# A change to a kernel

A Trainium2 kernel in raw Bass. Each change is traced through the code before it is run; then its result is given, and at the end why.

## The inputs

From the reference program:

~~~python
kernel_name = 'mk_adj_seq_d1_adj_r2_9c2efb'
~~~

The reference program's inputs, by name, type and shape:

~~~text
x: float32 [128, 64, 128]
adj: float32 [128, 64, 64]
L0_gnn_We1: float32 [256, 128]
L0_gnn_be1: float32 [128]
L0_gnn_ge: float32 [128]
L0_gnn_bge: float32 [128]
L0_gnn_We2: float32 [128, 128]
L0_gnn_be2: float32 [128]
L0_gnn_Wn1: float32 [256, 128]
L0_gnn_bn1: float32 [128]
L0_gnn_gn: float32 [128]
L0_gnn_bgn: float32 [128]
L0_gnn_Wn2: float32 [128, 128]
L0_gnn_bn2: float32 [128]
~~~

## The kernel

This version passes the check below.

~~~python
from contextlib import ExitStack
import numpy as np
import concourse.bass as bass
from concourse import mybir
F32 = mybir.dt.float32
F32R = mybir.dt.float32r
I32 = mybir.dt.int32
ALU = mybir.AluOpType
ACT = mybir.ActivationFunctionType
AXX = mybir.AxisListType.X
B, N, D = 128, 64, 128
PAIRS = B // 2
QUADS = PAIRS // 2
EPS = 1e-5
UNITS = 16
TILES = 8
K_B, K_A, K_S = 0, 64, 96
K_ROWS = 114
SLOT = 32
GS = 132
ROUNDS, ROUND = 4, 4
U_RING = 3
Z_RING = 8
X_RING = 5
NEWTON_C = (0.5 ** (1 / 3), 1.0, 2.0)
R_SCALE = 16.0
RSQRT_MAGIC = 0x5F3759DF - 2 ** 23 / 3
XT, XN, XW = 0, 128, 256
XCOLS = 320
W_A, W_B, BE1_R, GE_R, BGE_R, BE1_C, GE_C = 0, 128, 256, 384, 512, 640, 641
W1_COLS = 642
WN_A, WN_B, WE2T, BE2_BC, BN1_R, BN2_R, WN2, GN_C, BGN_C = 0, 128, 256, 384, 512, 640, 768, 896, 897
W2_COLS = 898
C_ID, C_MASK, C_ONES, C_ROWS = 0, 128, 384, 512
CONST_COLS = 528
class Quad:
    def __init__(self, c):
        self.c = c
    def __add__(self, d):
        return Quad(self.c + d)
    def __sub__(self, d):
        return Quad(self.c - d)
    def exists(self):
        return 0 <= self.c < QUADS
    def ring(self, n):
        return self.c % n
    def count(self, each=1):
        return (self.c + 1) * each
    def slot_count(self, n, each=16):
        return (self.c // n + 1) * each
    def unit(self, u):
        return self.c * UNITS + u
    def unit_count(self, u):
        return self.unit(u) + 1
    def round_count(self, r):
        return self.c * ROUNDS + r + 1
def schedule(iteration):
    for c in range(QUADS + 2):
        iteration(Quad(c))
def build(nc, xw, w1_in, w2_in, const_in, select_in, out):
    ctx = ExitStack()
    with ctx:
        def sb(name, shape, dt=F32):
            return ctx.enter_context(nc.sbuf_tensor(name, shape, dt))
        def pb(name, shape):
            return ctx.enter_context(nc.psum_tensor(name, shape, F32))
        def sem(name):
            return ctx.enter_context(nc.semaphore(name))
        def dram(name, shape):
            return nc.dram_tensor(name, shape, F32, kind="Internal").ap()
        store_ab = dram("store_ab", (QUADS, 2, 2, 2, 128, D))
        store_s = dram("store_s", (QUADS, 2, 4, 128, N))
        store_r = dram("store_r", (QUADS, 4, 128, 32))
        w1 = sb("w1", [128, W1_COLS])
        w2 = sb("w2", [128, W2_COLS])
        const = sb("const", [128, CONST_COLS])
        select = sb("select", [128, 16 * N])
        ident = const[:, C_ID:C_ID + 128]
        mask = const[:, C_MASK:C_MASK + 256].rearrange("q (t p) -> q t p", p=4)
        ones_a = const[:, C_ONES:C_ONES + N]
        ones_b = const[:, C_ONES + N:C_ONES + 2 * N]
        rowmask = const[:, C_ROWS:C_ROWS + 16].rearrange("q (m t) -> q m t", m=4)
        be1_r, ge_r, bge_r = (w1[:, o:o + D] for o in (BE1_R, GE_R, BGE_R))
        bn1_r, bn2_r = (w2[:, o:o + D] for o in (BN1_R, BN2_R))
        wn1 = w2[:, WN_A:WN_A + 2 * D].rearrange("q (m f) -> q m f", m=2)
        mean = sb("mean", [128, 6])
        w1c = sb("w1c", [128, 2, D])
        w_h = sb("w_h", [128, D])
        be1c_col = sb("be1c_col", [128, 1])
        be1c_r = sb("be1c_r", [128, D])
        bge_s = sb("bge_s", [128, D])
        bias_hl = sb("bias_hl", [128, 4, D], F32R)
        gconst = sb("gconst", [128, 4, D])
        grow = sb("grow", [128, 2, D])
        wc = sb("wc", [128, D])
        v_r = sb("v_r", [128, D])
        eps = sb("eps", [128, 2])
        minus_half = sb("minus_half", [128, 2])
        newton_c = sb("newton_c", [128, 3])
        warm = sb("warm", [128, 2])
        zero = sb("zero", [128, 1])
        xin = sb("xin", [128, X_RING, 2, XCOLS])
        ab = sb("ab", [128, 2, 2, D])
        ab_hl = sb("ab_hl", [128, 2, 2, 2, D], F32R)
        abT = sb("abT", [128, 2, 256])
        abG = sb("abG", [128, 2, 256])
        ge_c = sb("ge_c", [128, 2])
        sq = sb("sq", [128, 2, 256])
        ve = sb("ve", [128, 2, N])
        y = sb("y", [128, 2, N])
        nt = sb("nt", [128, 2, 2, N])
        std = sb("std", [128, 2, N])
        s_hl = sb("s_hl", [128, 2, 4, N], F32R)
        r = sb("r", [128, 32, 2, 2])
        rT = sb("rT", [128, 4, 32])
        xb = sb("xb", [128, 2, 2, D])
        vb = sb("vb", [128, 2, D])
        gmov = [sb(f"gmov{n}", [128, 4, 4 * D], F32R) for n in range(2)]
        lsta = [sb(f"lsta{n}", [128, 2, 16 * N], F32R) for n in range(2)]
        rwa = [sb(f"rwa{n}", [128, 4, 32]) for n in range(2)]
        wsel = [sb(f"wsel{n}", [128, UNITS * TILES, SLOT]) for n in range(2)]
        z = sb("z", [128, Z_RING, TILES, D])
        g = sb("g", [128, Z_RING, TILES, GS])
        ms = sb("ms", [128, 2, GS])
        mT = sb("mT", [128, 2, 128])
        hpre = sb("hpre", [128, 2, D])
        hsq = sb("hsq", [128, 2, D])
        var = sb("var", [128, 2])
        vpe = sb("vpe", [128, 2])
        rstd = sb("rstd", [128, 2])
        n1 = sb("n1", [128, 2, D])
        g2T = sb("g2T", [128, 2, 128])
        outs = sb("outs", [128, 2, 2, D])
        up = [pb(f"up{n}", [128, TILES, D]) for n in range(U_RING)]
        msg = pb("msg", [128, 512])
        p = pb("p", [128, 512])
        up_flat = [u[:].rearrange("q t f -> q (t f)") for u in up]
        first_ab = [up_flat[2][:, 0:512], up_flat[1][:, 0:512]]
        first_v, first_r = up_flat[2][:, 512:512 + 2 * N], up_flat[2][:, 768:768 + 128]
        w1_loaded, w2_loaded = sem("w1_loaded"), sem("w2_loaded")
        const_loaded, select_loaded = sem("const_loaded"), sem("select_loaded")
        x_in = [sem(f"x_in{n}") for n in range(X_RING)]
        ab_stored, s_stored, r_stored = sem("ab_stored"), sem("s_stored"), sem("r_stored")
        g_in = [sem(f"g_in{n}") for n in range(2)]
        l_in = [sem(f"l_in{n}") for n in range(2)]
        r_in = [sem(f"r_in{n}") for n in range(2)]
        out_stored = [sem(f"out_stored{n}") for n in range(2)]
        centred, gmov_const, lsta_const = sem("centred"), sem("gmov_const"), sem("lsta_const")
        gconst_done = sem("gconst_done")
        fold_in, fold_full, fold_done = sem("fold_in"), sem("fold_full"), sem("fold_done")
        pool_const, ones_done = sem("pool_const"), sem("ones_done")
        zero_done, wsel_zero = sem("zero_done"), sem("wsel_zero")
        s_first, g_first, g_second = sem("s_first"), sem("g_first"), sem("g_second")
        abT_full, abT_done, sq_done = sem("abT_full"), sem("abT_done"), sem("sq_done")
        abG_done, ge_done = sem("abG_done"), sem("ge_done")
        ab_full, ab_done, hi_done, lo_done = sem("ab_full"), sem("ab_done"), sem("hi_done"), sem("lo_done")
        v_full, ve_done, y_done = sem("v_full"), sem("ve_done"), sem("y_done")
        r_done, std_done, s_hi_done, s_done = sem("r_done"), sem("std_done"), sem("s_hi_done"), sem("s_done")
        rT_full, rT_done = sem("rT_full"), sem("rT_done")
        wsel_done, xb_done, vb_done = sem("wsel_done"), sem("xb_done"), sem("vb_done")
        u_full, z_done, g_done, sum_done = sem("u_full"), sem("z_done"), sem("g_done"), sem("sum_done")
        ms_done = [sem(f"ms_done{n}") for n in range(2)]
        mT_full, mT_done = sem("mT_full"), sem("mT_done")
        h_full, h_read, var_done = sem("h_full"), sem("h_read"), sem("var_done")
        rstd_done, n1_done, n1T_full, g2_done = sem("rstd_done"), sem("n1_done"), sem("n1T_full"), sem("g2_done")
        y_full, out_done = sem("y_full"), sem("out_done")
        dve_step, pool_step = sem("dve_step"), sem("pool_step")
        newton_step, pool_vb, pool_rstd = sem("newton_step"), sem("pool_vb"), sem("pool_rstd")
        out_v = out.rearrange("(k pair par) i f -> k (par i) pair f", pair=2, par=2)
        block = ctx.enter_context(nc.Block())
        @block.sync
        def _(sp):
            def load_x(k):
                if k.c >= X_RING:
                    sp.wait_ge(h_full, (k - X_RING).count())
                    sp.wait_ge(xb_done, (k - X_RING).count())
                sp.dma_start(xin[:, k.ring(X_RING)].rearrange("q a c -> q (a c)"), xw[k.c]).then_inc(x_in[k.ring(X_RING)], 16)
            def store_products(k):
                sp.wait_ge(lo_done, k.count())
                sp.dma_start(store_ab[k.c].rearrange("a m l q f -> q (a m l) f"),
                             ab_hl[:].bitcast(F32).rearrange("q a m l f -> q (a m l) f")).then_inc(ab_stored, 16)
            def load_g(k, pair):
                if k.c >= 1:
                    sp.wait_ge(z_done, (k - 1).unit_count(8 * pair + 7))
                if pair == 0:
                    sp.wait_ge(ab_stored, k.count(16))
                gv = gmov[pair][:].bitcast(F32)
                src = store_ab[k.c][pair, 1].rearrange("l (jl ph) f -> (l jl) ph f", ph=4)
                sp.dma_start(gv[K_B:K_A].rearrange("q ph (t f) -> q ph t f", t=4),
                             src.unsqueeze(2).to_broadcast([64, 4, 4, D])).then_inc(g_in[pair], 16)
                src = store_ab[k.c][pair, 0].rearrange("l (r p) f -> (l r) (p f)", p=8)
                sp.dma_start(gv[K_A:K_S].rearrange("q (h par) x -> q h (par x)", h=2),
                             src.unsqueeze(1).to_broadcast([32, 2, 8 * D])).then_inc(g_in[pair], 16)
            def store_std(k):
                sp.wait_ge(s_done, k.count())
                sp.dma_start(store_s[k.c].rearrange("a c q j -> q (a c) j"),
                             s_hl[:].bitcast(F32).rearrange("q a c j -> q (a c) j")).then_inc(s_stored, 16)
            def load_first_g(h, signal):
                gv = gmov[0][:].bitcast(F32)
                src = store_ab[0][0, 1].rearrange("l (jl ph) f -> (l jl) ph f", ph=4)
                for ph in (2 * h, 2 * h + 1):
                    sp.dma_start(gv[K_B:K_A, ph].rearrange("q (t f) -> q t f", t=4),
                                 src[:, ph].unsqueeze(1).to_broadcast([64, 4, D])).then_inc(signal, 16)
                src = store_ab[0][0, 0].rearrange("l (r p) f -> (l r) (p f)", p=8)
                sp.dma_start(gv[K_A:K_S].rearrange("q (h par) x -> q h (par x)", h=2)[:, h], src).then_inc(signal, 16)
            def load_s(k, pair):
                if pair == 0 and k.c or pair == 1 and k.c == 0:
                    sp.wait_ge(s_stored, k.count(16))
                lv = lsta[pair][:].bitcast(F32)
                sv = store_s[k.c][pair].rearrange("c (par i) j -> c par (i j)", par=2)
                for par in range(2):
                    sp.dma_start(lv[K_S:K_S + 16, par],
                                 sv[:, par].rearrange("c (tl x) -> c tl x", tl=4)).then_inc(l_in[pair], 16)
            def store_rT(k):
                sp.wait_ge(rT_done, k.count())
                sp.dma_start(store_r[k.c].rearrange("p q e -> q p e"), rT[:]).then_inc(r_stored, 16)
            def load_r(k):
                sp.wait_ge(r_stored, k.count(16))
                sp.dma_start(rwa[k.ring(2)][:].rearrange("q s e -> q (s e)"),
                             store_r[k.c].rearrange("p (jl s) e -> (p jl) (s e)", s=4)).then_inc(r_in[k.ring(2)], 16)
            def store_out(k):
                sp.wait_ge(out_done, k.count())
                sp.dma_start(out_v[k.c], outs[:, k.ring(2)]).then_inc(out_stored[k.ring(2)], 16)
            sp.dma_start(w1[:], w1_in).then_inc(w1_loaded, 16)
            load_x(Quad(0))
            sp.dma_start(const[:], const_in).then_inc(const_loaded, 16)
            sp.dma_start(select[:], select_in).then_inc(select_loaded, 16)
            load_x(Quad(1))
            sp.dma_start(w2[:], w2_in).then_inc(w2_loaded, 16)
            load_x(Quad(2))
            store_products(Quad(0))
            sp.wait_ge(ab_stored, 16)
            load_first_g(0, g_first)
            load_r(Quad(0))
            sp.wait_ge(lsta_const, 1)
            sp.wait_ge(s_first, 16)
            load_s(Quad(0), 0)
            load_first_g(1, g_second)
            sp.wait_ge(lsta_const, 2)
            store_products(Quad(1))
            def iteration(k):
                if k.exists():
                    load_g(k, 1)
                    load_s(k, 1)
                if (k + 3).exists():
                    load_x(k + 3)
                if (k + 1).exists():
                    store_std(k + 1)
                if (k - 2).exists():
                    store_out(k - 2)
                if (k + 1).exists():
                    load_g(k + 1, 0)
                    load_s(k + 1, 0)
                    store_rT(k + 1)
                    load_r(k + 1)
                if (k + 2).exists():
                    store_products(k + 2)
            schedule(iteration)
            for n in range(2):
                sp.wait_ge(out_stored[n], QUADS // 2 * 16)
        @block.gpsimd
        def _(pool):
            def squares(k):
                pool.wait_ge(abT_done, k.count())
                if (k - 1).exists():
                    pool.wait_ge(v_full, (k - 1).count())
                nc.gpsimd.tensor_tensor(sq[:], abT[:], abT[:], ALU.mult).then_inc(sq_done, 1)
            def split(k):
                pool.wait_ge(ab_done, k.c)
                if (k - 1).exists():
                    pool.wait_ge(ab_stored, (k - 1).count(16))
                nc.gpsimd.tensor_copy(ab_hl[:, :, :, 0], ab[:]).then_inc(hi_done, 1)
                pool.wait_ge(hi_done, k.count())
                nc.gpsimd.tensor_tensor(ab_hl[:, :, :, 1], ab[:], ab_hl[:, :, :, 0].bitcast(F32),
                                        ALU.subtract).then_inc(lo_done, 1)
            def newton(k):
                pool.wait_ge(y_done, k.count())
                done = 0
                def step(ins):
                    nonlocal done
                    done += 1
                    ins.then_inc(newton_step, 1)
                    pool.wait_ge(newton_step, (k - 2).count(11) + done)
                for n in range(3):
                    step(nc.gpsimd.tensor_tensor(nt[:, 0], y[:], y[:], ALU.mult))
                    step(nc.gpsimd.tensor_tensor(nt[:, 1], nt[:, 0], ve[:], ALU.mult))
                    step(nc.gpsimd.tensor_tensor(nt[:, 0], newton_c[:, n:n + 1].unsqueeze(2).to_broadcast([128, 2, N]), nt[:, 1],
                                                 ALU.subtract))
                    if n < 2:
                        step(nc.gpsimd.tensor_tensor(y[:], y[:], nt[:, 0], ALU.mult))
                pool.wait_ge(rT_full, (k - 1).count())
                nc.gpsimd.tensor_tensor(r[:].rearrange("q jl a h -> q a jl h"),
                                        y[:].rearrange("q a (jl h) -> q a jl h", h=2),
                                        nt[:, 0].rearrange("q a (jl h) -> q a jl h", h=2), ALU.mult).then_inc(r_done, 1)
            def deviations(k):
                pool.wait_ge(r_done, k.count())
                if (k - 1).exists():
                    pool.wait_ge(s_stored, (k - 1).count(16))
                if k.c == 1:
                    pool.wait_ge(s_first, 16)
                v = ve[:].rearrange("q a (jl h) -> q a jl h", h=2)
                rv = r[:].rearrange("q jl a h -> q a jl h")
                nc.gpsimd.tensor_tensor(std[:].rearrange("q a (jl h) -> q a jl h", h=2), v, rv, ALU.mult).then_inc(std_done, 1)
                for c in range(2):
                    last = nc.gpsimd.tensor_tensor(s_hl[:, :, c].rearrange("q a (jl h) -> q a jl h", h=2), v, rv, ALU.mult)
                last.then_inc(s_hi_done, 1)
                pool.wait_ge(std_done, k.count())
                pool.wait_ge(s_hi_done, k.count())
                nc.gpsimd.tensor_tensor(s_hl[:, :, 2:4], std[:].unsqueeze(2).to_broadcast([128, 2, 2, N]),
                                        s_hl[:, :, 0:2].bitcast(F32), ALU.subtract).then_inc(s_done, 1)
            def select_weights(k):
                pool.wait_ge(x_in[k.ring(X_RING)], k.slot_count(X_RING))
                if (k - 2).exists():
                    pool.wait_ge(sum_done, (k - 2).round_count(3))
                w = xin[:, k.ring(X_RING), :, XW:XW + 64]
                nc.gpsimd.tensor_tensor(wsel[k.ring(2)][:, :, 0:4].rearrange("q (a t) p -> q a t p", a=2),
                                        w.unsqueeze(3).to_broadcast([128, 2, 64, 4]),
                                        mask.unsqueeze(1).to_broadcast([128, 2, 64, 4]), ALU.mult).then_inc(wsel_done, 1)
            def node_bias(k):
                pool.wait_ge(ms_done[1], k.count())
                if (k - 1).exists():
                    pool.wait_ge(h_read, (k - 1).count())
                nc.gpsimd.tensor_tensor(vb[:], v_r[:].unsqueeze(1).to_broadcast([128, 2, D]),
                                        ms[:, :, D:D + 1].to_broadcast([128, 2, D]), ALU.mult).then_inc(pool_vb, 1)
                pool.wait_ge(pool_vb, k.count())
                nc.gpsimd.tensor_tensor(vb[:], vb[:], bn1_r.unsqueeze(1).to_broadcast([128, 2, D]),
                                        ALU.add).then_inc(vb_done, 1)
            def residual(k):
                if (k - 2).exists():
                    pool.wait_ge(out_done, (k - 2).count())
                nc.gpsimd.tensor_tensor(xb[:, k.ring(2)], xin[:, k.ring(X_RING), :, XN:XN + D],
                                        bn2_r.unsqueeze(1).to_broadcast([128, 2, D]), ALU.add).then_inc(xb_done, 1)
            def normalise(k):
                pool.wait_ge(var_done, k.count())
                nc.gpsimd.tensor_tensor(vpe[:], var[:], eps[:], ALU.add).then_inc(pool_rstd, 1)
                pool.wait_ge(pool_rstd, k.count())
                nc.gpsimd.tensor_tensor(rstd[:], vpe[:], minus_half[:], ALU.pow).then_inc(rstd_done, 1)
                pool.wait_ge(rstd_done, k.count())
                if (k - 1).exists():
                    pool.wait_ge(n1T_full, (k - 1).count())
                nc.gpsimd.tensor_tensor(n1[:], hpre[:], rstd[:].unsqueeze(2).to_broadcast([128, 2, D]),
                                        ALU.mult).then_inc(n1_done, 1)
            nc.gpsimd.memset(zero[:], 0.0).then_inc(zero_done, 1)
            nc.gpsimd.memset(wsel[0][:], 0.0).then_inc(pool_const, 1)
            nc.gpsimd.memset(eps[:], EPS).then_inc(pool_const, 1)
            nc.gpsimd.memset(minus_half[:], -0.5).then_inc(pool_const, 1)
            for n, c in enumerate(NEWTON_C):
                nc.gpsimd.memset(newton_c[:, n:n + 1], 3 * c * c).then_inc(pool_const, 1)
            nc.gpsimd.memset(g[:, :, :, D:D + 1], 1.0).then_inc(ones_done, 1)
            pool.wait_ge(pool_const, 6)
            pool.wait_ge(const_loaded, 16)
            pool.wait_ge(gconst_done, 1)
            squares(Quad(1))
            select_weights(Quad(0))
            split(Quad(1))
            pool.wait_ge(w2_loaded, 16)
            pool.wait_ge(wsel_zero, 1)
            def iteration(k):
                if (k + 1).exists():
                    newton(k + 1)
                    deviations(k + 1)
                    select_weights(k + 1)
                if (k - 1).exists():
                    if k.c == 1:
                        pool.wait_ge(fold_done, 1)
                    node_bias(k - 1)
                if (k + 2).exists():
                    squares(k + 2)
                if (k - 1).exists():
                    residual(k - 1)
                    normalise(k - 1)
                if (k + 2).exists():
                    split(k + 2)
            schedule(iteration)
        @block.scalar
        def _(act):
            def copy_abT(k):
                act.wait_ge(abT_full, k.count())
                if (k - 1).exists():
                    act.wait_ge(v_full, (k - 1).count())
                    act.wait_ge(sq_done, (k - 1).count())
                nc.scalar.activation(abT[:, 0], p[:, 0:256], ACT.Identity, bias=be1c_col[:])
                nc.scalar.copy(abT[:, 1], p[:, 256:512]).then_inc(abT_done, 1)
            def scaled_abT(k):
                nc.scalar.activation(abG[:, 0].rearrange("q (a i r) -> q a r i", a=2, r=8),
                                     p[:, 0:256].rearrange("q (a r i) -> q a r i", a=2, r=8),
                                     ACT.Identity, scale=ge_c[:, 0:1])
                nc.scalar.activation(abG[:, 1].rearrange("q (a j par) -> q a par j", a=2, par=2),
                                     p[:, 256:512].rearrange("q (a par j) -> q a par j", a=2, par=2),
                                     ACT.Identity, scale=ge_c[:, 1:2]).then_inc(abG_done, 1)
            def copy_ab(k, src):
                act.wait_ge(ab_full, k.count())
                act.wait_ge(lo_done, (k - 1).count())
                nc.scalar.copy(ab[:].rearrange("q a m f -> q (a m f)"), src).then_inc(ab_done, 1)
            def copy_rT(k):
                act.wait_ge(rT_full, k.count())
                if (k - 1).exists():
                    act.wait_ge(r_stored, (k - 1).count(16))
                src = (p[:, 256:384] if k.c else first_r).rearrange("q (pt tq p) -> q p tq pt", pt=8, tq=4)
                nc.scalar.copy(rT[:].rearrange("q p (tq pt) -> q p tq pt", tq=4), src).then_inc(rT_done, 1)
            def copy_messages(k, pair):
                act.wait_ge(sum_done, k.round_count(2 * pair + 1))
                if (k - 1).exists():
                    act.wait_ge(mT_full, (k - 1).count())
                    act.wait_ge(vb_done, (k - 1).count())
                nc.scalar.copy(ms[:, pair, 0:D + 1], msg[:, 0:D + 1]).then_inc(ms_done[pair], 1)
            def copy_mT(k):
                act.wait_ge(mT_full, k.count())
                if (k - 1).exists():
                    act.wait_ge(h_full, (k - 1).count())
                nc.scalar.copy(mT[:].rearrange("q a f -> q (a f)"), p[:, 0:256]).then_inc(mT_done, 1)
            def node_gelu(k):
                act.wait_ge(n1T_full, k.count())
                if (k - 1).exists():
                    act.wait_ge(y_full, (k - 1).count())
                nc.scalar.activation(g2T[:].rearrange("q a f -> q (a f)"), p[:, 0:256], ACT.Gelu,
                                     bias=w2[:, BGN_C:BGN_C + 1], scale=w2[:, GN_C:GN_C + 1]).then_inc(g2_done, 1)
            def node_variance(k):
                act.wait_ge(h_read, k.count())
                if (k - 1).exists():
                    act.wait_ge(pool_rstd, (k - 1).count())
                for a in range(2):
                    last = nc.scalar.activation(hsq[:, a], hpre[:, a], ACT.Square, scale=D ** -0.5,
                                                accum_out=var[:, a:a + 1])
                last.then_inc(var_done, 1)
            def edge_gelu(k, u):
                act.wait_ge(z_done, k.unit_count(u))
                slot = u % Z_RING
                nc.scalar.activation(g[:, slot, :, 0:D], z[:, slot], ACT.Gelu).then_inc(g_done, 1)
            def lsta_constants(n):
                nc.scalar.copy(lsta[n][:], select[:].unsqueeze(1).to_broadcast([128, 2, 16 * N])).then_inc(lsta_const, 1)
            def gmov_constants(n):
                nc.scalar.copy(gmov[n][K_S:128], gconst[K_S:128].rearrange("q t f -> q (t f)").unsqueeze(1)
                               .to_broadcast([32, 4, 4 * D])).then_inc(gmov_const, 1)
            act.wait_ge(zero_done, 1)
            nc.scalar.activation(warm[:, 0:1], zero[:], ACT.Gelu)
            nc.scalar.copy(wsel[1][:].rearrange("q t s -> q (t s)"),
                           zero[:].to_broadcast([128, UNITS * TILES * SLOT])).then_inc(wsel_zero, 1)
            act.wait_ge(centred, 1)
            copy_abT(Quad(0))
            act.wait_ge(ge_done, 1)
            scaled_abT(Quad(0))
            act.wait_ge(ab_full, 1)
            nc.scalar.copy(ab_hl[:, :, :, 0], first_ab[0].rearrange("q (a m f) -> q a m f", a=2, m=2)).then_inc(hi_done, 1)
            act.wait_ge(select_loaded, 16)
            lsta_constants(0)
            copy_abT(Quad(1))
            scaled_abT(Quad(1))
            copy_rT(Quad(0))
            act.wait_ge(rT_done, 1)
            nc.scalar.dma_start(store_r[0].rearrange("p q e -> q p e"), rT[:]).then_inc(r_stored, 16)
            act.wait_ge(s_done, 1)
            for a, signal in enumerate((s_first, s_stored)):
                nc.scalar.dma_start(store_s[0][a].rearrange("c q j -> q c j"),
                                    s_hl[:, a].bitcast(F32)).then_inc(signal, 16)
            copy_ab(Quad(1), first_ab[1])
            act.wait_ge(gconst_done, 1)
            gmov_constants(0)
            lsta_constants(1)
            gmov_constants(1)
            act.wait_ge(w2_loaded, 16)
            def iteration(k):
                for u in range(UNITS):
                    if u == 7:
                        if (k + 1).exists():
                            act.wait_ge(rT_full, (k + 1).count())
                        if (k - 1).exists():
                            copy_mT(k - 1)
                        if (k + 1).exists():
                            copy_rT(k + 1)
                    if u == 15 and (k - 1).exists():
                        node_gelu(k - 1)
                    if k.exists():
                        if u == 0 and k.c == 0:
                            act.wait_ge(ones_done, 1)
                        edge_gelu(k, u)
                    if u == 0 and (k + 2).exists():
                        copy_abT(k + 2)
                    if u == 1 and (k + 2).exists():
                        scaled_abT(k + 2)
                    if u == 3 and (k - 1).exists():
                        copy_messages(k - 1, 1)
                    if u == 10 and (k - 1).exists():
                        node_variance(k - 1)
                    if u == 10 and k.exists():
                        copy_messages(k, 0)
                    if u == 11 and (k + 2).exists():
                        copy_ab(k + 2, p[:])
            schedule(iteration)
        @block.vector
        def _(dve):
            steps = [0]
            def link(ins):
                steps[0] += 1
                ins.then_inc(dve_step, 1)
                dve.wait_ge(dve_step, steps[0])
            def variance(k):
                dve.wait_ge(v_full, k.count())
                if (k - 1).exists():
                    dve.wait_ge(s_done, (k - 1).count())
                nc.vector.tensor_scalar(ve[:].rearrange("q a j -> q (a j)"), p[:, 256:256 + 2 * N] if k.c else first_v, 0.0, EPS,
                                        ALU.max, ALU.add).then_inc(ve_done, 1)
            def first_guess(k):
                dve.wait_ge(ve_done, k.count())
                nc.vector.tensor_scalar(y[:].bitcast(I32), ve[:].bitcast(I32), -0.5, float(RSQRT_MAGIC), ALU.mult,
                                        ALU.add).then_inc(y_done, 1)
            def first_newton():
                dve.wait_ge(y_done, 1)
                for n, c in enumerate(NEWTON_C):
                    link(nc.vector.scalar_tensor_tensor(out=nt[:, 0], in0=y[:], scalar=-1.0, in1=y[:],
                                                        op0=ALU.mult, op1=ALU.mult))
                    link(nc.vector.tensor_tensor(nt[:, 1], nt[:, 0], ve[:], ALU.mult))
                    if n < 2:
                        link(nc.vector.scalar_tensor_tensor(out=y[:], in0=nt[:, 1], scalar=3 * c * c, in1=y[:],
                                                            op0=ALU.add, op1=ALU.mult))
                    else:
                        for a in range(2):
                            last = nc.vector.scalar_tensor_tensor(
                                out=r[:, :, a],
                                in0=nt[:, 1, a].rearrange("q (jl h) -> q jl h", h=2), scalar=3 * c * c,
                                in1=y[:, a].rearrange("q (jl h) -> q jl h", h=2), op0=ALU.add, op1=ALU.mult)
                        last.then_inc(r_done, 1)
            def first_squares():
                dve.wait_ge(abT_done, 1)
                nc.vector.tensor_tensor(sq[:], abT[:], abT[:], ALU.mult).then_inc(sq_done, 1)
            def first_low_parts():
                dve.wait_ge(hi_done, 1)
                nc.vector.tensor_tensor(ab_hl[:, :, :, 1], first_ab[0].rearrange("q (a m f) -> q a m f", a=2, m=2),
                                        ab_hl[:, :, :, 0].bitcast(F32), ALU.subtract).then_inc(lo_done, 1)
            def first_deviations():
                dve.wait_ge(r_done, 1)
                v = ve[:].rearrange("q a (jl h) -> q a jl h", h=2)
                rv = r[:].rearrange("q jl a h -> q a jl h")
                nc.vector.tensor_tensor(std[:].rearrange("q a (jl h) -> q a jl h", h=2), v, rv, ALU.mult).then_inc(std_done, 1)
                for c in range(2):
                    last = nc.vector.tensor_tensor(s_hl[:, :, c].rearrange("q a (jl h) -> q a jl h", h=2), v, rv, ALU.mult)
                last.then_inc(s_hi_done, 1)
                dve.wait_ge(std_done, 1)
                dve.wait_ge(s_hi_done, 1)
                nc.vector.tensor_tensor(s_hl[:, :, 2:4], std[:].unsqueeze(2).to_broadcast([128, 2, 2, N]),
                                        s_hl[:, :, 0:2].bitcast(F32), ALU.subtract).then_inc(s_done, 1)
            def node_sum(k):
                dve.wait_ge(h_full, k.count())
                dve.wait_ge(vb_done, k.count())
                if (k - 1).exists():
                    dve.wait_ge(n1_done, (k - 1).count())
                nc.vector.tensor_tensor(hpre[:].rearrange("q a f -> q (a f)"), p[:, 0:256],
                                        vb[:].rearrange("q a f -> q (a f)"), ALU.add).then_inc(h_read, 1)
            def finish(k):
                dve.wait_ge(y_full, k.count())
                dve.wait_ge(xb_done, k.count())
                if (k - 2).exists():
                    dve.wait_ge(out_stored[k.ring(2)], (k - 2).slot_count(2))
                nc.vector.tensor_tensor(outs[:, k.ring(2)].rearrange("q a f -> q (a f)"), p[:, 0:256],
                                        xb[:, k.ring(2)].rearrange("q a f -> q (a f)"), ALU.add).then_inc(out_done, 1)
            def scale(k, u):
                dve.wait_ge(u_full, k.unit_count(u))
                if u == 0:
                    dve.wait_ge(r_in[k.ring(2)], k.slot_count(2))
                s, tq = divmod(u, 4)
                rv = rwa[k.ring(2)][:, s, TILES * tq:TILES * (tq + 1)]
                nc.vector.tensor_tensor(z[:, u % Z_RING], up[k.unit(u) % U_RING][:],
                                        rv.unsqueeze(2).to_broadcast([128, TILES, D]), ALU.mult).then_inc(z_done, 1)
            dve.wait_ge(w1_loaded, 16)
            w1v = w1[:, W_A:W_A + 2 * D].rearrange("q (m f) -> q m f", m=2)
            nc.vector.reduce_sum(mean[:, 0:2], w1v, axis=AXX)
            link(nc.vector.reduce_sum(mean[:, 2:3], be1_r, axis=AXX))
            link(nc.vector.tensor_scalar(mean[:, 0:3], mean[:, 0:3], 1.0 / D, None, ALU.mult))
            nc.vector.tensor_scalar(be1c_col[:], w1[:, BE1_C:BE1_C + 1], mean[:, 2:3], None, ALU.subtract)
            nc.vector.tensor_scalar(w1c[:, 0], w1v[:, 0], mean[:, 0:1], None, ALU.subtract)
            nc.vector.tensor_scalar(w1c[:, 1], w1v[:, 1], mean[:, 1:2], 1.0 / 64, ALU.subtract, ALU.mult).then_inc(centred, 1)
            nc.vector.tensor_scalar(ge_c[:, 0:1], w1[:, GE_C:GE_C + 1], 1 / R_SCALE, None, ALU.mult)
            nc.vector.tensor_scalar(ge_c[:, 1:2], w1[:, GE_C:GE_C + 1], 64 / R_SCALE, None, ALU.mult).then_inc(ge_done, 1)
            nc.vector.tensor_scalar(bge_s[:], bge_r, 1 / R_SCALE ** 2, None, ALU.mult)
            link(nc.vector.tensor_scalar(be1c_r[:], be1_r, mean[:, 2:3], None, ALU.subtract))
            link(nc.vector.scalar_tensor_tensor(out=be1c_r[:], in0=be1c_r[:], scalar=1 / R_SCALE, in1=ge_r,
                                                op0=ALU.mult, op1=ALU.mult))
            sources = ((0, bge_s[:]), (2, be1c_r[:]))
            for m, src in sources:
                last = nc.vector.tensor_copy(bias_hl[:, m], src)
            link(last)
            for m, src in sources:
                last = nc.vector.tensor_tensor(bias_hl[:, m + 1], src, bias_hl[:, m].bitcast(F32), ALU.subtract)
            link(last)
            dve.wait_ge(const_loaded, 16)
            q = slice(K_S, 128)
            bias = [bias_hl[q, m].bitcast(F32) for m in range(4)]
            link(nc.vector.tensor_scalar(grow[q, 0], bias[2], rowmask[q, 2, 0:1], None, ALU.mult))
            link(nc.vector.scalar_tensor_tensor(out=grow[q, 1], in0=bias[3], scalar=rowmask[q, 3, 0:1],
                                                in1=grow[q, 0], op0=ALU.mult, op1=ALU.add))
            first_squares()
            first_low_parts()
            variance(Quad(0))
            first_guess(Quad(0))
            first_newton()
            first_deviations()
            for tl in range(4):
                last = nc.vector.scalar_tensor_tensor(out=gconst[q, tl], in0=bias[0], scalar=rowmask[q, 0, tl:tl + 1],
                                                      in1=grow[q, 1], op0=ALU.mult, op1=ALU.add)
            link(last)
            for tl in range(4):
                last = nc.vector.scalar_tensor_tensor(out=gconst[q, tl], in0=bias[1], scalar=rowmask[q, 1, tl:tl + 1],
                                                      in1=gconst[q, tl], op0=ALU.mult, op1=ALU.add)
            last.then_inc(gconst_done, 1)
            dve.wait_ge(w2_loaded, 16)
            nc.vector.reduce_sum(mean[:, 3:5], wn1, axis=AXX)
            link(nc.vector.reduce_sum(mean[:, 5:6], bn1_r, axis=AXX))
            link(nc.vector.tensor_scalar(mean[:, 3:6], mean[:, 3:6], 1.0 / D, None, ALU.mult))
            nc.vector.tensor_scalar(w_h[:], wn1[:, 0], mean[:, 3:4], None, ALU.subtract)
            nc.vector.tensor_scalar(bn1_r, bn1_r, mean[:, 5:6], None, ALU.subtract)
            nc.vector.tensor_scalar(wn1[:, 1], wn1[:, 1], mean[:, 4:5], None, ALU.subtract).then_inc(fold_in, 1)
            variance(Quad(1))
            first_guess(Quad(1))
            def iteration(k):
                for u in range(UNITS):
                    if k.exists():
                        scale(k, u)
                    if u == 5 and k.c == 0:
                        dve.wait_ge(fold_full, 1)
                        nc.vector.tensor_copy(wc[:], p[:, 0:D])
                        nc.vector.tensor_copy(v_r[:], p[:, D:2 * D]).then_inc(fold_done, 1)
                    if u == 5 and (k - 2).exists():
                        finish(k - 2)
                    if u == 10:
                        if (k + 2).exists():
                            dve.wait_ge(v_full, (k + 2).count())
                        if (k - 1).exists():
                            node_sum(k - 1)
                        if (k + 2).exists():
                            variance(k + 2)
                    if u == 11 and (k + 2).exists():
                        first_guess(k + 2)
            schedule(iteration)
        @block.tensor
        def _(pe):
            def feature_products(k):
                pe.wait_ge(x_in[k.ring(X_RING)], k.slot_count(X_RING))
                xT = xin[:, k.ring(X_RING), :, XT:XT + 128]
                nc.tensor.matmul(p[:, 0:256], w1c[:, 0], xT, start=True, stop=True)
                nc.tensor.matmul(p[:, 256:512], w1c[:, 1], xT, start=True, stop=True).then_inc(abT_full, 1)
            def transpose_abG(k, dst):
                pe.wait_ge(abG_done, k.count())
                for a in range(2):
                    for m in range(2):
                        last = nc.tensor.transpose(dst[:, 256 * a + D * m:256 * a + D * m + D],
                                                   abG[:, m, 128 * a:128 * a + 128], ident)
                last.then_inc(ab_full, 1)
            def variances(k, dst):
                pe.wait_ge(sq_done, k.count())
                for a in range(2):
                    for t in range(3):
                        for par in range(2):
                            s = slice(128 * a + 64 * par, 128 * a + 64 * par + 64)
                            left, right = ((abT[:, 0, s], abT[:, 1, s]), (sq[:, 0, s], ones_a), (ones_b, sq[:, 1, s]))[t]
                            last = nc.tensor.matmul(dst[64 * par:64 * par + 64, N * a:N * a + N], left, right,
                                                    start=(t == 0), stop=(t == 2))
                last.then_inc(v_full, 1)
            def transpose_r(k, dst):
                pe.wait_ge(r_done, k.count())
                nc.tensor.transpose(dst, r[:].rearrange("q jl a h -> q (jl a h)"), ident).then_inc(rT_full, 1)
            def u_product(k, u):
                pair = u // 8
                if u % 8 == 0:
                    if pair:
                        pe.wait_ge(g_in[1], k.count(32))
                    elif k.c:
                        pe.wait_ge(g_in[0], 32 * k.c)
                    else:
                        pe.wait_ge(g_first, 48)
                    pe.wait_ge(l_in[pair], k.count(32))
                if k.unit(u) == 4:
                    pe.wait_ge(g_second, 48)
                n = k.unit(u)
                if n >= U_RING:
                    pe.wait_ge(z_done, k.unit_count(u - U_RING))
                h, tq = divmod(u % 8, 4)
                for par in range(2):
                    selector = lsta[pair][0:K_ROWS, par, 256 * tq:256 * tq + 256].rearrange("q (e h) -> q h e", h=2)
                    last = nc.tensor.matmul(up[n % U_RING][:, 4 * par:4 * par + 4, :].rearrange("q t f -> q (t f)"),
                                            selector[:, h], gmov[pair][0:K_ROWS, 2 * h + par, :],
                                            start=True, stop=True)
                last.then_inc(u_full, 1)
            def weighted_sum(k, r):
                if r == 0:
                    pe.wait_ge(wsel_done, k.count())
                if r == 2:
                    pe.wait_ge(ms_done[0], k.count())
                elif r == 0 and (k - 1).exists():
                    pe.wait_ge(ms_done[1], (k - 1).count())
                ws = wsel[k.ring(2)][:].rearrange("q t s -> q (t s)")
                for u in range(ROUND * r, ROUND * r + ROUND):
                    pe.wait_ge(g_done, k.unit_count(u))
                    tq = u % 4
                    for tl0 in range(2):
                        for c in range(4):
                            tile = 4 * (c // 2) + 2 * (c % 2) + tl0
                            at0 = SLOT * (TILES * u + tile) - 16 * tl0 - 4 * tq
                            last = nc.tensor.matmul(msg[32 * c:32 * c + 32, 0:D + 1], ws[:, at0:at0 + 32],
                                                    g[:, u % Z_RING, tile, 0:D + 1], start=(u % 8 == 0 and tl0 == 0),
                                                    stop=(u % 8 == 7 and tl0 == 1))
                last.then_inc(sum_done, 1)
            def transpose_messages(k):
                for a in range(2):
                    pe.wait_ge(ms_done[a], k.count())
                for a in range(2):
                    last = nc.tensor.transpose(p[:, 128 * a:128 * a + 128], ms[:, a, 0:D], ident)
                last.then_inc(mT_full, 1)
            def node_hidden(k):
                pe.wait_ge(mT_done, k.count())
                for a in range(2):
                    o = p[:, 128 * a:128 * a + 128]
                    nc.tensor.matmul(o, mT[:, a], wc[:], start=True, stop=False)
                    last = nc.tensor.matmul(o, xin[:, k.ring(X_RING), a, XT:XT + 128], w_h[:], start=False, stop=True)
                last.then_inc(h_full, 1)
            def transpose_n1(k):
                pe.wait_ge(n1_done, k.count())
                for a in range(2):
                    last = nc.tensor.transpose(p[:, 128 * a:128 * a + 128], n1[:, a], ident)
                last.then_inc(n1T_full, 1)
            def node_output(k):
                pe.wait_ge(g2_done, k.count())
                for a in range(2):
                    last = nc.tensor.matmul(p[:, 128 * a:128 * a + 128], g2T[:, a], w2[:, WN2:WN2 + D],
                                            start=True, stop=True)
                last.then_inc(y_full, 1)
            pe.wait_ge(centred, 1)
            feature_products(Quad(0))
            pe.wait_ge(const_loaded, 16)
            transpose_abG(Quad(0), first_ab[0])
            pe.wait_ge(abT_done, 1)
            variances(Quad(0), first_v)
            feature_products(Quad(1))
            transpose_abG(Quad(1), first_ab[1])
            transpose_r(Quad(0), first_r)
            pe.wait_ge(s_done, 1)
            for n in range(4):
                nc.tensor.matmul(msg[:, 0:256], w1c[:, 0], xin[:, 0, :, XT:XT + 128], start=True, stop=True)
            pe.wait_ge(abT_done, 2)
            variances(Quad(1), p[:, 256:384])
            pe.wait_ge(gmov_const, 1)
            def fold_weights():
                pe.wait_ge(w2_loaded, 16)
                pe.wait_ge(fold_in, 1)
                nc.tensor.matmul(p[:, 0:D], w2[:, WE2T:WE2T + D], wn1[:, 1], start=True, stop=True)
                nc.tensor.matmul(p[:, D:2 * D], w2[:, BE2_BC:BE2_BC + D], wn1[:, 1], start=True,
                                 stop=True).then_inc(fold_full, 1)
            def iteration(k):
                nxt, two, prev, old = (k + 1).exists(), (k + 2).exists(), k - 1, k - 2
                def products_ahead(r):
                    if r == 0 and old.exists():
                        if nxt:
                            pe.wait_ge(ab_done, k.c + 1)
                        transpose_n1(old)
                    if r == 2:
                        if old.exists():
                            pe.wait_ge(out_done, old.count())
                        elif k.c == 0:
                            pe.wait_ge(fold_done, 1)
                        else:
                            pe.wait_ge(abG_done, (k + 2).count())
                        if prev.exists():
                            transpose_messages(prev)
                        if nxt:
                            transpose_r(k + 1, p[:, 256:384])
                def products_within(r):
                    if r == 0 and two:
                        if old.exists():
                            pe.wait_ge(g2_done, old.count())
                        elif k.c == 0:
                            pe.wait_ge(ve_done, 2)
                        else:
                            pe.wait_ge(ab_done, k.c + 1)
                        feature_products(k + 2)
                    if r == 1:
                        if two:
                            pe.wait_ge(abG_done, (k + 2).count())
                        if k.c == 0:
                            fold_weights()
                        if old.exists():
                            node_output(old)
                    if r == 2:
                        if prev.exists():
                            pe.wait_ge(mT_done, prev.count())
                        if nxt:
                            pe.wait_ge(rT_done, (k + 1).count())
                        if prev.exists():
                            node_hidden(prev)
                        if two:
                            variances(k + 2, p[:, 256:384])
                    if r == 3 and two:
                        if prev.exists():
                            pe.wait_ge(h_read, prev.count())
                        pe.wait_ge(ve_done, (k + 2).count())
                        transpose_abG(k + 2, p)
                for r in range(ROUNDS):
                    products_ahead(r)
                    for u in range(ROUND * r, ROUND * r + ROUND):
                        if u == (3, 6, 11, 14)[r]:
                            products_within(r)
                        if k.exists():
                            if k.unit(u) == 1:
                                pe.wait_ge(ab_done, 1)
                            if k.unit(u) == 2:
                                pe.wait_ge(rT_done, 1)
                                pe.wait_ge(lo_done, 1)
                            if k.unit(u) == 8:
                                pe.wait_ge(gmov_const, 2)
                            u_product(k, u)
                    if r >= 1 and k.exists():
                        weighted_sum(k, r - 1)
                    elif r == 0 and prev.exists():
                        weighted_sum(prev, 3)
            schedule(iteration)
_WEIGHTS = ['We1', 'be1', 'ge', 'bge', 'We2', 'be2', 'Wn1', 'bn1', 'gn', 'bgn', 'Wn2', 'bn2']
def _constants():
    const = np.zeros((128, CONST_COLS), np.float32)
    const[:, C_ID:C_ID + 128] = np.eye(128)
    p, jl = np.divmod(np.arange(128), 32)
    h, tq, par, tl = np.unravel_index(np.arange(64), (2, 4, 2, 4))
    i = tl[None, :] * 16 + tq[None, :] * 4 + p[:, None]
    j = 2 * jl[:, None] + h[None, :]
    slot = np.arange(4)[None, None, :] == p[:, None, None]
    const[:, C_MASK:C_MASK + 256] = (slot & (i != j)[:, :, None]).reshape(128, 256)
    const[:, C_ONES:C_ONES + N] = 1.0 / D
    const[:, C_ONES + N:C_ONES + 2 * N] = 64.0 * 64.0 / D
    rows = np.zeros((128, 4, 4), np.float32)
    for t in range(4):
        for m in range(2):
            rows[K_S + 4 * m + t, m, t] = rows[K_S + 8 + 4 * m + t, m, t] = 1
    rows[K_S + 16, 2], rows[K_S + 17, 3] = 1, 1
    const[:, C_ROWS:C_ROWS + 16] = rows.reshape(128, 16)
    pattern = np.ones((128, 16, 32, 2), np.float32)
    q = np.arange(64) % 32
    pattern[0:64] = (q[:, None] == np.arange(32)[None, :])[:, None, :, None]
    q = np.arange(32) % 16
    pattern[64:96] = (q[:, None] == np.arange(16)[None, :])[:, :, None, None]
    return const, pattern.reshape(128, 16 * N)
def kernel(x, adj, **weights):
    import concourse.bacc as _bacc
    from concourse.bass_utils import run_bass_kernel_spmd as _run
    w = {name: np.asarray(weights[f"L0_gnn_{name}"]) for name in _WEIGHTS}
    x, adj = np.asarray(x), np.asarray(adj)
    nodes = x.reshape(QUADS, 2, 128, D)
    edges = adj.reshape(QUADS, 2, 2, 4, 4, 4, 32, 2).transpose(0, 5, 6, 1, 7, 4, 2, 3).reshape(QUADS, 128, 2, 64)
    xT = nodes.transpose(0, 3, 1, 2)
    xw = np.concatenate([xT, nodes.transpose(0, 2, 1, 3), edges], axis=3)
    def rows(v):
        return np.broadcast_to(v[None, :], (128, D))
    def col(v):
        return v[:, None]
    w1 = np.concatenate([w["We1"][:D], w["We1"][D:], rows(w["be1"]), rows(w["ge"]), rows(w["bge"]), col(w["be1"]), col(w["ge"])],
                        axis=1)
    w2 = np.concatenate([w["Wn1"][:D], w["Wn1"][D:], w["We2"].T, np.broadcast_to(col(w["be2"]), (128, D)), rows(w["bn1"]),
                         rows(w["bn2"]), w["Wn2"], col(w["gn"]), col(w["bgn"])], axis=1)
    const, pattern = _constants()
    given = {"xw": xw.reshape(QUADS, 128, 2 * XCOLS), "w1": w1, "w2": w2, "const": const, "pattern": pattern}
    nc = _bacc.Bacc("TRN2", target_bir_lowering=False, num_devices=1)
    arrays, args = {}, []
    for name, a in given.items():
        a = np.ascontiguousarray(a)
        arrays[f"in_{name}"] = a
        args.append(nc.dram_tensor(f"in_{name}", a.shape, mybir.dt.from_np(a.dtype), kind="ExternalInput").ap())
    args.append(nc.dram_tensor("out_x", (B, N, D), F32, kind="ExternalOutput").ap())
    build(nc, *args)
    r = _run(nc, [arrays], core_ids=[0])
    return r.results[0]["out_x"]
~~~

## The check

Each version is built for the chip and then run in the instruction-level simulator with its race detector on. The run must end, and the outputs must be finite and agree with the reference within bounds. A version can fail by a data race, a semaphore race, a deadlock, NaN or inf, wrong values, a read of memory that it has not written, or a refusal by the build. The simulator fills memory that was never written with NaN and refuses most reads of bytes that still belong to an earlier tile. The race detector takes semaphore waits and drains, with what follows from them, as order. Queue order serves between TensorE's matmuls and transposes, except in the row-tile case below; on another engine it does not order a compute instruction's write after an earlier compute instruction's read, whatever the distance. It also counts as data races, when nothing orders them, two engines on one PSUM bank and 32-partition quadrant, reads included; two matmuls from different row tiles of one tiling mode into one bank and quadrant; and two Pool instructions in which different Q7 cores both read or both write the same 16 partitions, the cores being counted from each operand's start partition. A wait on an engine's compute instruction covers its earlier compute instructions. Most reads of SBUF or PSUM bytes last written under another tensor's name are refused, padding included.

## Change 1, to the kernel above

~~~diff
--- before.py
+++ after.py
@@ -355,19 +355,21 @@
             split(Quad(1))
             pool.wait_ge(w2_loaded, 16)
             pool.wait_ge(wsel_zero, 1)
+            newton(Quad(1))
             def iteration(k):
+                if (k + 2).exists():
+                    squares(k + 2)
                 if (k + 1).exists():
-                    newton(k + 1)
                     deviations(k + 1)
                     select_weights(k + 1)
                 if (k - 1).exists():
                     if k.c == 1:
                         pool.wait_ge(fold_done, 1)
                     node_bias(k - 1)
+                    residual(k - 1)
                 if (k + 2).exists():
-                    squares(k + 2)
-                if (k - 1).exists():
-                    residual(k - 1)
+                    newton(k + 2)
+                if (k - 1).exists():
                     normalise(k - 1)
                 if (k + 2).exists():
                     split(k + 2)
@@ -619,17 +621,15 @@
                         dve.wait_ge(fold_full, 1)
                         nc.vector.tensor_copy(wc[:], p[:, 0:D])
                         nc.vector.tensor_copy(v_r[:], p[:, D:2 * D]).then_inc(fold_done, 1)
-                    if u == 5 and (k - 2).exists():
-                        finish(k - 2)
-                    if u == 10:
-                        if (k + 2).exists():
-                            dve.wait_ge(v_full, (k + 2).count())
-                        if (k - 1).exists():
-                            node_sum(k - 1)
+                    if u == 5:
+                        if (k - 2).exists():
+                            finish(k - 2)
                         if (k + 2).exists():
                             variance(k + 2)
-                    if u == 11 and (k + 2).exists():
+                    if u == 6 and (k + 2).exists():
                         first_guess(k + 2)
+                    if u == 10 and (k - 1).exists():
+                        node_sum(k - 1)
             schedule(iteration)
         @block.tensor
         def _(pe):
@@ -760,6 +760,8 @@
                             pe.wait_ge(abG_done, (k + 2).count())
                         if prev.exists():
                             transpose_messages(prev)
+                        if two:
+                            pe.wait_ge(ve_done, (k + 2).count())
                         if nxt:
                             transpose_r(k + 1, p[:, 256:384])
                 def products_within(r):
@@ -778,19 +780,15 @@
                             fold_weights()
                         if old.exists():
                             node_output(old)
-                    if r == 2:
-                        if prev.exists():
-                            pe.wait_ge(mT_done, prev.count())
-                        if nxt:
-                            pe.wait_ge(rT_done, (k + 1).count())
-                        if prev.exists():
-                            node_hidden(prev)
                         if two:
                             variances(k + 2, p[:, 256:384])
+                    if r == 2 and prev.exists():
+                        pe.wait_ge(mT_done, prev.count())
+                        node_hidden(prev)
                     if r == 3 and two:
                         if prev.exists():
                             pe.wait_ge(h_read, prev.count())
-                        pe.wait_ge(ve_done, (k + 2).count())
+                        pe.wait_ge(rT_done, (k + 1).count())
                         transpose_abG(k + 2, p)
                 for r in range(ROUNDS):
                     products_ahead(r)
~~~

### Trace

1. The diff, hunk by hunk.
- Pool: `newton(Quad(1))` moves before the loop. In iteration k the order becomes squares(k+2), deviations(k+1), select_weights(k+1), node_bias(k-1), residual(k-1), newton(k+2), normalise(k-1), split(k+2). This touches `sq`, `y`, `nt`, `r`, `newton_step`, `sq_done` and `r_done`.
- DVE: `variance(k + 2)` moves from u=10 to u=5, after `finish(k - 2)`. `first_guess` moves to u=6. The explicit v_full wait before node_sum is gone. This touches `p[:, 256:384]`, `ve` and `y`.
- PE, products_ahead r=2: a new wait on `ve_done` (k+2) sits between transpose_messages and transpose_r.
- PE, products_within: `variances(k + 2, p[:, 256:384])` moves from r=2 (u=11) to r=1 (u=6), right after `fold_weights()` and `node_output(old)`. The `rT_done` wait moves from r=2 to r=3, where it replaces `ve_done`.

2. Pool's `newton_step` counts. newton(Quad(1)) waits for `(k - 2).count(11) + done`, where Quad(-1).count(11) = 0, so it counts 1 to 11. newton(2) in iteration 0 waits from 12 upward. Each newton makes 4+4+3 = 11 steps, so the numbers agree.

3. Does the new Pool order deadlock at the start? newton(1) needs y_done 2. DVE's first_guess(1) gives that before its loop, after v_full 2 and s_done 1. PE's variances(1) needs sq_done 2, which squares(1) gives earlier on Pool. The final write of `r` needs rT_full 1, from the PE prologue. All of these are reachable.

4. Iteration 0 across the engines.
- Pool squares(2) waits for abT_done 3 and v_full 2. ACT copy_abT(2) follows abT_full 3, which PE gives at u=3.
- PE at u=6 waits for abG_done 3 and then runs the fold and variances(2).
- DVE at u=5 waits for fold_full, then v_full 3. variance(2) also needs s_done 2, from deviations(1), which needs r_done 2 and the stores.
- u_product(5) needs z_done 3, so PE reaches u=6 without DVE going past u=5.
- newton(2) needs y_done 3 (DVE u=6) and rT_full 2 (PE r=2, after ve_done 3).
- No cycle appears.

5. A middle trip, k=5. PE at u=6 needs sq_done 8 from squares(7), the first Pool work of the trip. Pool's previous trip ended with normalise(3), fed by ACT at u=10 of trip 4, and split(6), fed by ACT at u=11 of trip 4. DVE variance(7) needs s_done 7 from deviations(6). Its r_done 7 comes from newton(6) in trip 4, which needs rT_full 6 from PE r=2 of trip 4. That chain closes. In trip 30 `two` is false, so the new variance, newton and ve_done parts all drop out together.

6. Are `y`, `ve` and `r` reused too early? variance(k+2) waits for `s_done` (k+1), which follows deviations(k+1) and so also newton(k+1)'s last reads of `y` and `ve`. newton(k+2) rewrites `r` after rT_full (k+1). Pool has by then waited on `std_done` and `s_hi_done` of deviations(k+1), the readers of `r`. `sq` is rewritten after v_full of the previous quad. The buffers in SBUF hold.

7. The bank of `p`. `p = pb("p", [128, 512])` is 512 fp32 = 2 KiB per partition, one whole bank. Columns 0:256 and 256:384 share it. The Trainium skill's PSUM page states that two different engines on one bank and quadrant at once collide even at disjoint columns, so each PE write needs order against each DVE or ACT read of any column.

8. Is the moved variances(2) ordered with the fold's readers in trip 0? PE issues
`nc.tensor.matmul(p[:, D:2 * D], ...).then_inc(fold_full, 1)`
and then, in the same `r == 1` branch, `variances(k + 2, p[:, 256:384])`. Its only wait is `pe.wait_ge(sq_done, k.count())`, value 3. After `dve.wait_ge(fold_full, 1)`, DVE runs `tensor_copy(wc[:], p[:, 0:D])` and `tensor_copy(v_r[:], p[:, D:2 * D])`, which raise fold_done. PE waits for `fold_done` only at r=2, in products_ahead, after the variances. Does sq_done 3 imply fold_done? Pool's squares(2) waits for abT_done 3 and v_full 2. Pool waits for fold_done only at k=1. So nothing orders these. PE writes partitions 0-63 and 64-127 of the bank while DVE reads all 128. The two accesses race.
In the version before, variances came at u=11, behind the fold_done wait of r=2.

9. The same spot for k=2 to 29. `node_output(old)` raises y_full, and DVE's `finish` then reads `p[:, 0:256]`. PE goes on to variances(k+2) with only sq_done (k+2) in front. `out_done` (old) is waited for at r=2, too late. squares(k+2) depends on ACT's abT_done and an older v_full, not on out_done of k-2. This is a second unordered pair, repeated each trip.

10. DVE's variance against PE's r=2 writes. At k=1, PE waits for abG_done 4, already satisfied, and issues transpose_messages(0) into `p[:, 0:256]`. The new `ve_done` wait stands after it. After v_full 4, DVE reads `p[:, 256:384]` in variance(3), which is free to overlap the transposes. For k≥2 the out_done wait covers finish, but variance comes after finish on DVE, so this pair is open too. transpose_r itself is closed by the ve_done wait.

11. ACT's reads of `p`. copy_mT and copy_rT both come after `rT_full` (k+1). PE's next writes are node_hidden after mT_done, and transpose_abG after h_read and the moved rT_done. From k=1, node_hidden(prev) waits only for mT_done, while ACT's copy_rT(k+1) reads `p[:, 256:384]` after copy_mT. rT_done used to be waited for before node_hidden and now comes only at r=3. This is a further unordered PE write and ACT read in one bank.

12. Weighing. No deadlock, stale buffer or illegal operand was found. The columns are disjoint, so values alone would not show the fault. The earliest fault is in trip 0: the variances(2) matmuls against DVE's copies of `wc` and `v_r` out of the same bank, with no semaphore path on any schedule. Steps 9, 10 and 11 add more of the same kind. The race detector should report a PSUM bank conflict.

Verdict before the run: it fails with a data race (chance of passing: 3 in 100).

### Result

The version failed with a data race.

~~~text
PsumBankConflict: PSUM bank conflict (core 0): PE WRITE(p) and the earlier DVE READ(p) both use PSUM bank 7, partitions 0-31, and nothing orders them: the earlier instruction is DVE instruction #59 and engine PE is only synchronized with DVE instructions through #54.
Prior Instruction I-4832 : DVE TensorCopy out=[dt.float32@v_r_set:[[128, 128], [1, 128]]] in=[dt.float32@p_set+128:[[512, 128], [1, 128]]]  update:S[fold_done]++1
Current Instruction I-6366 :  PE Matmult wait:S[sq_done]>=3 out=[dt.float32@p_set+256:[[512, 64], [1, 64]]] in=[dt.float32@abT_set+256:[[512, 128], [1, 64]], dt.float32@abT_set:[[512, 128], [1, 64]]] start_tensor_calc=True stop_tensor_calc=False tile_size=(128, 64) tile_position=(0, 0) 
~~~

## Trying a fix

Step 8 found this: PE instruction I-6366, behind only `sq_done` 3, starts variances(2) in bank 7 while DVE I-4832, which raises `fold_done`, reads `p` for `v_r`; DVE is known only through #54, not #59. Steps 9, 10 and 11 name the sibling pairs, mended too.

~~~diff
--- before.py
+++ after.py
@@ -759,8 +759,8 @@
                         else:
                             pe.wait_ge(abG_done, (k + 2).count())
+                        if two:
+                            pe.wait_ge(ve_done, (k + 2).count())
                         if prev.exists():
                             transpose_messages(prev)
-                        if two:
-                            pe.wait_ge(ve_done, (k + 2).count())
                         if nxt:
                             transpose_r(k + 1, p[:, 256:384])
@@ -777,12 +777,13 @@
                         if two:
                             pe.wait_ge(abG_done, (k + 2).count())
+                            variances(k + 2, p[:, 256:384])
                         if k.c == 0:
                             fold_weights()
                         if old.exists():
                             node_output(old)
-                        if two:
-                            variances(k + 2, p[:, 256:384])
                     if r == 2 and prev.exists():
                         pe.wait_ge(mT_done, prev.count())
+                        if nxt:
+                            pe.wait_ge(rT_done, (k + 1).count())
                         node_hidden(prev)
                     if r == 3 and two:
~~~

The variances now precede the fold and `node_output`, so `fold_full` or `y_full` puts every DVE read of `p` after both groups of matmuls. `ve_done` then guards transpose_messages, and `rT_done` guards node_hidden and, through `h_full`, node_sum. The added waits depend on earlier work only: deviations(k+1) and copy_rT(k+1) need nothing PE issues later. The remaining risk is a deadlock or a hidden hazard among the Pool moves; the traced chains for `ve`, `y`, `nt` and `r` close. Chance of passing: 88 in 100.

The patched version passed the check.

The pass confirms the bank's order in the simulator, not on a chip. The patch cures the fault and keeps the earlier variances; `finish` now also waits behind them, and transpose_messages no longer overlaps DVE's variance. The forecast's "`fold_full` or `y_full`" leaves out trip 1, where neither occurs and `v_full` suffices; step 6 traced no `nt`. The r=3 `rT_done` wait adds no order in the patched version: from trip 1 on the wait before node_hidden covers it, and in trip 0 `weighted_sum(k, 1)` has already waited for `g_done` of unit 7, which ACT raises after copy_rT(k + 1). No hunk was tested alone.

## Why change 1 failed

The deciding rule, in the check's statement and in the Trainium skill's PSUM page, is that two engines on one bank and quadrant need an order, disjoint columns and reads included. Before the change, `fold_done` stood in front of trip 0's variances. The page reports `PSUM_COLLISION` and mostly wrong data for the reader, here `wc` or `v_r`, when such accesses overlap on a chip; whether they do is timing, not run.

The trace in hindsight. Step 8 decided it, and the message bears it out. The counts in steps 2 to 5 hold on recount: 11 Newton steps, `sq_done` 8 and `s_done` 7 at k=5, and `two` false from trip 30. The races of steps 9, 10 and 11 stand in the failing code but are not in the message, so they are shown by reading only; the patched version orders all three. The failing run does not test step 4's "No cycle appears", since the detector stopped in trip 0. The patched version ran to its end, which shows the same for its own order of fold and variances.

To carry over. When PE writes into a shared PSUM bank move earlier, list every DVE and ACT read of that bank, on the quadrants written, that the write now comes near, disjoint columns included, and find the semaphore waits that order each against the write, before it or after it. Check the first trip separately when it carries one-off work such as `fold_weights()`.
